# A change to a kernel

A Trainium2 kernel in raw Bass. Each change is traced through the code before it is run; then its result is given, and at the end why.

## The inputs

From the reference program:

~~~python
kernel_name = 'mk_seq_preln_d1_jaxref_r4_e22d92'
~~~

The reference program's inputs, by name, type and shape:

~~~text
L0_attn_x: float32 [4, 2048, 256]
L0_attn_mask: int32 [4, 512]
L0_attn_Wq: float32 [256, 256]
L0_attn_bq: float32 [256]
L0_attn_Wk: float32 [256, 256]
L0_attn_bk: float32 [256]
L0_attn_Wv: float32 [256, 256]
L0_attn_bv: float32 [256]
L0_attn_Wo: float32 [256, 256]
L0_attn_bo: float32 [256]
L0_ffn_router_w: float32 [8, 256]
L0_ffn_w1: float32 [8, 512, 256]
L0_ffn_b1: float32 [8, 512]
L0_ffn_w2: float32 [8, 256, 512]
L0_ffn_b2: float32 [8, 256]
~~~

## The kernel

This version passes the check below. Parts that the changes do not touch are left out, as marked.

~~~python
import math
from contextlib import ExitStack
import concourse.bass as bass
from concourse import mybir
F32, F16, BF16 = mybir.dt.float32, mybir.dt.float16, mybir.dt.bfloat16
I32, U32 = mybir.dt.int32, mybir.dt.uint32
ACT = mybir.ActivationFunctionType
ALU = mybir.AluOpType
AX = mybir.AxisListType
P = 128
B, S, D = 4, 2048, 256
H, HD = 16, 16
E, F = 8, 512
T = B * S
C = 128
STEPS = S // C
KC = D // P
VC = HD + 1
HC = H // KC
PAIRS = H // 2
STACK = 3 * 2 * HD
FC = F // P
MT = 256
CAP = T + MT
NT = (2 * T + E * (MT - 1)) // MT
DUMMY = E * CAP
ROWS = DUMMY + E * MT
ROW = D + 4
TOKEN, PROB1, PROB2, FIRST = range(D, ROW)
WS = 16.0
QS = 0.5
EPS = 1e-5
DEN_EPS = 1e-6 * QS * QS
C_IDENT, C_IOTA8, C_CAPS, C_TRI8, C_TILES = 0, 128, 136, 144, 208
C_POW, C_LN, C_PAD, C_TOKEN, C_END = 280, 284, 285, 287, 287 + STEPS * B
H_TRI, H_ONES, H_END = 0, 128, 256
B_IDENT, B_MASK, B_BLOCK, B_END = 0, P, P + C, P + C + KC * HC * VC
def constants():
# ... lines 39 to 56 left out
    b[:, B_BLOCK:] = np.tile(np.repeat(p[:, None] // HD == np.arange(HC), VC, axis=1), (1, KC))
    return f, h, b
def build(nc, x, wqkvo, bqk, bv, bo, rw, w1, b1, w2, b2, cf, ch, cb, out):
    qk_dram = nc.dram_tensor("qk_parts", (2, 2, 4, P, B * C), F16, kind="Internal").ap()
    xg_dram = nc.dram_tensor("expert_in", (ROWS, ROW), F32, kind="Internal").ap()
    x_steps = x.rearrange("(b i p) d -> i p b d", b=B, p=C)
    out_steps = out[0:T].rearrange("(b i p) d -> i p b d", b=B, p=C)
    with ExitStack() as ctx:
        def sem(name):
            return ctx.enter_context(nc.semaphore(name))
        def sb(name, shape, dt, where=ctx):
            return where.enter_context(nc.sbuf_tensor(name, shape, dt))
        def ps(name):
            return ctx.enter_context(nc.psum_tensor(name, [P, 512], F32))
# ... lines 71 to 74 left out
        cbs = sb("cbs", [P, B_END], BF16)
        b1s = sb("b1s", [P, E * FC], F32)
        table = sb("table", [1, 2, NT], I32)
        tile_expert = sb("tile_expert", [P, NT], F32)
        pads = sb("pads", [P, 2, ROW], F32)
        att = ExitStack()
        kst = sb("kst", [P, 2, PAIRS, B * C], F16, att)
        qst = sb("qst", [P, 2, PAIRS, 2, B * C], F16, att)
        ahl = sb("ahl", [P, 2, 2, H * C], F16, att)
        vhl = sb("vhl", [P, 2, 2, B, H * VC], F16, att)
        v = sb("v", [P, 2, B, H, VC], F32, att)
        qf = sb("qf", [P, 2, 2, B * C], F32, att)
        kf = sb("kf", [P, 2, B * C], F32, att)
        qkhl = sb("qkhl", [P, 2, 4, B * C], F16, att)
        bqks = sb("bqks", [P, 4], F32, att)
        negb = sb("negb", [P, 4], F32, att)
        linb = sb("linb", [P, 4], F32, att)
        bvs = sb("bvs", [P, D], F32, att)
        bos = sb("bos", [P, D], F32, att)
# ... lines 94 to 102 left out
        st2 = sb("st2", [P, B, 6], F32, att)
        mv2 = sb("mv2", [P, B, 2], F32, att)
        ve2 = sb("ve2", [P, B], F32, att)
        rs2 = sb("rs2", [P, B], F32, att)
        xn = sb("xn", [P, B, D], F32, att)
        xT = sb("xT", [P, 2, KC, B * C], F16, att)
        et = sb("et", [P, 2, B * C], F32, att)
        lt = sb("lt", [P, 2, B * C], F32, att)
        kn = sb("kn", [P, B, D], F32, att)
        state = sb("state", [P, B, KC, HC * VC], F32, att)
        ut = sb("ut", [P, KC * HC * VC], F32, att)
        rden = sb("rden", [P, 2, H], F32, att)
        at = sb("at", [P, D], F32, att)
        aT = sb("aT", [P, 2, KC, C], F16, att)
        x1 = sb("x1", [P, B, D], F32, att)
        xn2 = sb("xn2", [P, 2, B, ROW], F32, att)
        xn2T = sb("xn2T", [P, 2, KC, C], F32, att)
        lg = sb("lg", [P, B, E], F32, att)
        mx = sb("mx", [P, B, 8], F32, att)
        ix = sb("ix", [P, B, 8], U32, att)
        ixf = sb("ixf", [P, B, 2], F32, att)
        pd = sb("pd", [P, 2, B], F32, att)
# ... lines 125 to 153 left out
        row_token = sb("row_token", [P, NT, 2], I32, moe)
        to_token = sb("to_token", [P, 2, 2], I32, moe)
        moe.close()
        pF = [ps("pF0"), ps("pF1")]
        pS = [ps("pS0"), ps("pS1")]
        pO = ps("pO")
        pA = ps("pA")
        pU = ps("pU")
        pR = ps("pR")
        ident = cfs[:, C_IDENT:C_IDENT + P]
        block_mask = cbs[:, B_BLOCK:B_END]
        ident16 = cbs[:, B_IDENT:B_IDENT + P]
        mask16 = cbs[:, B_MASK:B_MASK + C].unsqueeze(1).to_broadcast([P, 4, C])
        route_bank = lambda c, b: [pR, pS[0], pS[1], pF[0]][b] if c == STEPS + 1 else pR
        LOGITS, POS = KC * C, KC * C + B * E
        consts_in = sem("consts_in")
        cf_in = sem("cf_in")
        CONSTS = 16 * 7
        passed = {nc.vector.engine: sem("passed_dve"), nc.gpsimd.engine: sem("passed_pool")}
# ... lines 173 to 184 left out
        ln2_st, ln2_mv, ln2_ve, ln2_rs = sem("ln2_st"), sem("ln2_mv"), sem("ln2_ve"), sem("ln2_rs")
        xn_done, xr_in, xr_done = sem("xn_done"), sem("xr_in"), sem("xr_done")
        xT_ps, xT_hi, xT_lo = sem("xT_ps"), sem("xT_hi"), sem("xT_lo")
        qk_ps, qk_neg, qk_lin, qk_f = sem("qk_ps"), sem("qk_neg"), sem("qk_lin"), sem("qk_f")
        qk_hi, qk_lo, qk_out = sem("qk_hi"), sem("qk_lo"), sem("qk_out")
        stack_in = [sem("stack_in0"), sem("stack_in1")]
        v_ps, v_done, v_hi, v_lo = sem("v_ps"), sem("v_done"), sem("v_hi"), sem("v_lo")
        kn_ps, kn_done = sem("kn_ps"), sem("kn_done")
        sc_ps, sc_hi, sc_lo = sem("sc_ps"), sem("sc_hi"), sem("sc_lo")
        o_ps, den_add, den_rec, at_done = sem("o_ps"), sem("den_add"), sem("den_rec"), sem("at_done")
        u_ps, ut_done, state_new = sem("u_ps"), sem("ut_done"), sem("state_new")
        aT_ps, aT_hi, aT_lo, wo_ps = sem("aT_ps"), sem("aT_hi"), sem("aT_lo"), sem("wo_ps")
        x1_done, x1_out = sem("x1_done"), sem("x1_out")
        xn2_done, xn2T_ps, xn2T_done, lg_ps = sem("xn2_done"), sem("xn2T_ps"), sem("xn2T_done"), sem("lg_ps")
        rt = sem("rt")
        top_gap, top_exp = sem("top_gap"), sem("top_exp")
        cnt_done, carry_done, pos_ps = sem("cnt_done"), sem("carry_done"), sem("pos_ps")
        slot_done = sem("slot_done")
        scat_out = [sem("scat_out0"), sem("scat_out1")]
        tot_ps, tail_done, tail_out, tab = sem("tot_ps"), sem("tail_done"), sem("tail_out"), sem("tab")
        TAB = 14
        RT = 11
        def front_of(j, c):
            return 2 * j + c, j + c // 2
        LOOP0, LOOP1 = 5, 15
        END = STEPS + 3
        def iterations(engine, body):
            body(0, 0)
            body(0, 1, back=False)
            body(0, 1, front=False)
            for c in range(2, LOOP0):
                body(0, c)
            with engine.Fori(0, (LOOP1 - LOOP0) // 2) as j:
                for c in (LOOP0, LOOP0 + 1):
                    body(j, c)
            for c in range(LOOP1, END):
                body(0, c)
        def real(j, c):
            return not isinstance(j, int) or 0 <= c < STEPS
# ... lines 224 to 235 left out
        def tiles(engine, body, first=-2):
            for c in range(first, 2):
                body(0, c)
            with engine.Fori(0, (NT - 5) // 2) as j:
                for c in (2, 3):
                    body(j, c)
            for c in range(2 + (NT - 5) // 2 * 2, NT):
                body(0, c)
        def is_tile(j, c):
            return not isinstance(j, int) or 0 <= c < NT
        def feature_rows(m, par):
            return qf[:, par, m] if m < 2 else kf[:, m - 2]
        def carry_wait(engine):
            engine.sem_inc(passed[engine.engine], 1)
# ... lines 250 to 320 left out
            def load(j, c):
                t, th = front_of(j, c)
                if not is_tile(j, c):
                    return
                row = sp.value_load(table[0:1, 0, bass.ds(t, 1)], min_val=0, max_val=ROWS - MT)
                if c >= 2:
                    sp.wait_ge(gt_ps, t - 1)
                    sp.wait_ge(meta, t - 1)
                sp.dma_start(xg[:, c % 2], xg_dram[bass.ds(row, MT), :].rearrange("(s p) d -> p s d", p=P)).then_inc(xg_in[c % 2], 16)
            tiles(sp, load, 0)
        @block.tensor
        def _(pe):
            def split3(out, lhs, rhs, n, first=True):
                terms = [(a, b_, k) for a, b_ in ((0, 0), (0, 1), (1, 0)) for k in range(n)]
                for t, (a, b_, k) in enumerate(terms):
                    mm = nc.tensor.matmul(out, lhs(a, k), rhs(b_, k), start=(t == 0), stop=(t == len(terms) - 1))
                return mm
            def body(j, c, front=True, back=True):
# ... lines 339 to 346 left out
                def x_transposes(k):
                    if k == 0:
                        pe.wait_ge(xn_done, 4 * i + 4)
                    if c >= 1:
                        pe.wait_ge(v_done, 2 * i - 1 + k)
                    for b in range(B):
                        mm = nc.tensor.transpose(pF[k][:, b * C:(b + 1) * C], xn[:, b, k * P:(k + 1) * P], ident)
                    mm.then_inc(xT_ps, 1)
                def project(m):
                    if m == 0:
                        pe.wait_ge(xT_lo, 2 * i + 2)
                    if m >= 2:
                        pe.wait_ge(qk_lin, 4 * i + m - 1)
                    w, k0 = m // 2, (m % 2) * P
                    if c == 0 and m % 2 == 0:
                        pe.wait_ge(wsplit_lo, w + 1)
                    split3(pF[m % 2][:], lambda a, k: was[:, a, w, k, k0:k0 + P], lambda a, k: xT[:, a, k], KC).then_inc(qk_ps, 1)
                def values(n):
                    pe.wait_ge(qk_lin, 4 * i + 3 + n)
                    if c == 0 and n == 0:
                        pe.wait_ge(wsplit_lo, 4)
                    for b in (2 * n, 2 * n + 1):
                        mm = split3(pF[n][:, (b % 2) * D:(b % 2 + 1) * D], lambda a, k: xT[:, a, k, b * C:(b + 1) * C],
                                    lambda a, k: was[:, a, 2, k], KC)
                    mm.then_inc(v_ps, 1)
                def k_rows(n):
                    if n == 0:
                        pe.wait_ge(qk_f, 4 * s + 4)
                        if not first_s:
                            pe.wait_ge(ut_done, 4 * s)
                    else:
                        pe.wait_ge(kn_done, 2 * s + 1)
                    for b in (2 * n, 2 * n + 1):
                        for k in range(KC):
                            c0 = (b % 2) * D + k * P
                            mm = nc.tensor.transpose(pU[:, c0:c0 + P], kf[:, k, b * C:(b + 1) * C], ident)
                    mm.then_inc(kn_ps, 1)
                def scores(b, n):
                    g = 16 * s + 4 * b + n
                    if b == n == 0:
                        pe.wait_ge(stack_in[sp_], 144 * (j + (c - 1) // 2 + 1))
                    if not (first_s and 4 * b + n < 2):
                        pe.wait_ge(sc_lo, g - 1)
                    o = pS[n % 2]
                    nc.tensor.matmul(o[:], ident16, mask16, start=True, stop=False, skip_group_check=True)
                    for e in range(2):
                        pr = 2 * n + e
                        mm = nc.tensor.matmul(o[:, e * 2 * C:(e + 1) * 2 * C], kst[0:STACK, sp_, pr, b * C:(b + 1) * C],
                                              qst[0:STACK, sp_, pr, :, b * C:(b + 1) * C], start=False, stop=(e == 1),
                                              skip_group_check=True)
                    mm.then_inc(sc_ps, 1)
                def attend(b):
                    g = 4 * s + b
                    if first_s:
                        pe.wait_ge(zero_set, 1)
                    else:
                        pe.wait_ge(state_new, 4 * s - 3 + b)
                    if not (first_s and b == 0):
                        pe.wait_ge(at_done, g)
                    for k in range(KC):
                        nc.tensor.matmul(pO[:, k * HC * VC:(k + 1) * HC * VC], qf[:, sp_, k, b * C:(b + 1) * C], state[:, b, k],
                                         start=(k == 0), stop=False, skip_group_check=True)
                    pe.wait_ge(sc_lo, 4 * g + 4)
                    pe.wait_ge(v_lo, s + 1)
                    for h in range(H):
                        for a, b_ in ((0, 0), (0, 1), (1, 0)):
                            mm = nc.tensor.matmul(pO[:, h * VC:(h + 1) * VC], ahl[:, b % 2, a, h * C:(h + 1) * C],
                                                  vhl[:, sp_, b_, b, h * VC:(h + 1) * VC], start=False,
                                                  stop=(h == H - 1 and a == 1), skip_group_check=True)
                    mm.then_inc(o_ps, 1)
                    pe.wait_ge(kn_done, 2 * s + 2)
                    if not (first_s and b == 0):
                        pe.wait_ge(ut_done, g)
                    for k in range(KC):
                        mm = nc.tensor.matmul(pU[:, k * HC * VC:(k + 1) * HC * VC], kn[:, b, k * P:(k + 1) * P],
                                              v[:, sp_, b, k * HC:(k + 1) * HC].rearrange("p h c -> p (h c)"), start=True, stop=True)
                    mm.then_inc(u_ps, 1)
                def out_transpose(s, b):
                    g = 4 * s + b
                    pe.wait_ge(at_done, g + 1)
                    for k in range(KC):
                        mm = nc.tensor.transpose(pA[:, k * C:(k + 1) * C], at[:, k * P:(k + 1) * P], ident)
                    mm.then_inc(aT_ps, 1)
                def out_project(s, b):
                    g = 4 * s + b
                    pe.wait_ge(aT_lo, g + 1)
                    if not (first_s and b == 0):
                        pe.wait_ge(x1_done, g)
                    split3(pA[:, D:2 * D], lambda a, k: aT[:, a, k], lambda a, k: was[:, a, 3, k], KC).then_inc(wo_ps, 1)
                def route_transpose(b):
                    g = 4 * r + b
                    pe.wait_ge(xn2_done, g + 1)
                    if b == 0 and not first_r:
                        pe.wait_ge(slot_done, r)
                    for k in range(KC):
                        mm = nc.tensor.transpose(route_bank(c, b)[:, k * C:(k + 1) * C], xn2[:, c % 2, b, k * P:(k + 1) * P], ident)
                    mm.then_inc(xn2T_ps, 1)
                def route_logits(b):
                    g = 4 * r + b
                    pe.wait_ge(xn2T_done, g + 1)
                    for k in range(KC):
                        mm = nc.tensor.matmul(pR[:, LOGITS + b * E:LOGITS + (b + 1) * E], xn2T[:, b % 2, k], rws[:, k],
                                              start=(k == 0), stop=(k == KC - 1))
                    mm.then_inc(lg_ps, 1)
                def route_positions():
                    pe.wait_ge(cnt_done, q + 1)
# ... lines 453 to 463 left out
                    nc.tensor.matmul(o, chs[:, H_ONES:H_ONES + P], carry[:].unsqueeze(1).to_broadcast([P, B, E]), start=False,
                                     stop=True, skip_group_check=True).then_inc(pos_ps, 1)
                if fr:
                    x_transposes(0)
# ... lines 468 to 505 left out
                    project(3)
                if bk:
                    out_transpose(s, 0)
                    scores(1, 2)
                if ro:
                    route_transpose(0)
                if bk:
                    scores(1, 3)
                    out_project(s, 0)
                    scores(2, 0)
                if ro:
                    route_logits(0)
                    route_transpose(1)
                if bk:
                    attend(1)
                    scores(2, 1)
                if ro:
                    route_logits(1)
                    route_transpose(2)
                if fr:
                    values(0)
                if bk:
                    out_transpose(s, 1)
                    scores(2, 2)
# ... lines 530 to 553 left out
            pe.wait_ge(slot_done, STEPS)
            nc.tensor.matmul(pR[:, 0:E], chs[:, H_ONES:H_ONES + P], carry[:], start=True, stop=True).then_inc(tot_ps, 1)
            def tile(j, c):
                t, th = front_of(j, c)
# ... lines 558 to 571 left out
                def turn():
                    pe.wait_ge(xg_in[c % 2], 16 * (j + (c + 2) // 2 + 1))
                    if c + 2 >= 2:
                        pe.wait_ge(gt_lo, t + 1)
                    for k in range(KC):
                        for s in range(MT // P):
                            mm = nc.tensor.transpose(rows_T[c % 2][:, k * MT + s * P:k * MT + (s + 1) * P],
                                                     xg[:, c % 2, s, k * P:(k + 1) * P], ident)
                    mm.then_inc(gt_ps, 1)
                def second_layer():
                    e = pe.value_load(table[0:1, 1, bass.ds(t, 1)], min_val=0, max_val=E - 1)
                    pe.wait_ge(g_lo, t + 1)
                    if c == 0:
                        pe.wait_ge(w2_lo, W2Q)
                    if c >= 2:
                        pe.wait_ge(y_done, t - 1)
                    for s in range(MT // P):
                        mm = split3(y_bank[c % 2][:, s * D:(s + 1) * D], lambda a, f: ghl[:, c % 2, a, f, s * P:(s + 1) * P],
                                    lambda a, f: w2s[:, a, bass.ds(e, 1), f].rearrange("p e d -> p (e d)"), FC)
                    mm.then_inc(y_ps, 1)
                if is_tile(j, c + 1):
                    hidden_layer()
# ... lines 594 to 600 left out
        def _(act):
            raw = kst[:].bitcast(F32).rearrange("p a b c -> p (a b c)")[:, 0:4 * KC * D]
            act.dma_start(cbs[:], cb).then_inc(consts_in, 16)
            act.dma_start(raw.rearrange("p (w n) -> p w n", w=4 * KC),
                          wqkvo.rearrange("w (k p) n -> p (w k) n", p=P)).then_inc(raw_in, 16)
            def normalise(i, half, first=False):
                if half == 0:
                    act.wait_ge(x_in, 16 * i + 16)
                    act.wait_ge(ln1_sh, i + 1)
                    if not first:
                        act.wait_ge(xT_ps, 2 * i)
                for b in (2 * half, 2 * half + 1):
                    nc.scalar.activation(xn[:, b], xs[:, b], ACT.Identity, bias=sh1[:, b:b + 1], scale=rs1[:, b:b + 1]).then_inc(xn_done, 1)
# ... lines 614 to 621 left out
            def body(j, c, front=True, back=True):
# ... lines 623 to 629 left out
                def kn_rows(n):
                    act.wait_ge(kn_ps, 2 * s + 1 + n)
                    if c >= 2:
                        act.wait_ge(u_ps, 4 * s)
                    nc.scalar.activation(kn[:, 2 * n:2 * n + 2].rearrange("p b d -> p (b d)"), pU[:], ACT.Copy).then_inc(kn_done, 1)
                def score_hi(b, n):
                    g = 16 * s + 4 * b + n
                    act.wait_ge(sc_ps, g + 1)
                    if n == 0 and not (c == 1 and b < 2):
                        act.wait_ge(o_ps, 4 * s + b - 1)
                    nc.scalar.activation(ahl[:, b % 2, 0, n * 4 * C:(n + 1) * 4 * C], pS[n % 2][:], ACT.Relu).then_inc(sc_hi, 1)
                def x_hi(k):
                    act.wait_ge(xT_ps, 2 * i + k + 1)
                    if c >= 1:
                        act.wait_ge(v_ps, 2 * i)
                    nc.scalar.activation(xT[:, 0, k], pF[k][:], ACT.Copy).then_inc(xT_hi, 1)
                def feature_in(m):
                    act.wait_ge(qk_ps, 4 * i + m + 1)
                    if not (c == 0 and m < 2):
                        act.wait_ge(qk_f, 4 * i + m - 1)
                    e_, l_ = et[:, m % 2], lt[:, m % 2]
                    nc.scalar.activation(e_, pF[m % 2][:], ACT.Relu, bias=negb[:, m:m + 1], scale=-1.0 / WS).then_inc(qk_neg, 1)
                    nc.scalar.activation(l_, pF[m % 2][:], ACT.Relu, bias=linb[:, m:m + 1], scale=QS / WS).then_inc(qk_lin, 1)
                def feature_exp(m):
                    e_ = et[:, m % 2]
                    act.wait_ge(qk_neg, 8 * i + 2 * m + 1)
                    nc.scalar.activation(e_, e_, ACT.Exp, bias=cfs[:, C_LN:C_LN + 1], scale=-1.0).then_inc(qk_neg, 1)
                def feature(m):
                    feature_in(m)
                    feature_exp(m)
                def qk_high(m):
                    act.wait_ge(qk_f, 4 * i + m + 1)
                    if c >= 1:
                        act.wait_ge(qk_out, 16 * i)
                    nc.scalar.activation(qkhl[:, 0, m], feature_rows(m, par), ACT.Copy).then_inc(qk_hi, 1)
                def v_high():
                    act.wait_ge(v_done, 2 * i + 2)
                    if c >= 2:
                        act.wait_ge(o_ps, 4 * (i - 1))
                    nc.scalar.activation(vhl[:, par, 0].rearrange("p b n -> p (b n)"),
                                         v[:, par].rearrange("p b h c -> p (b h c)"), ACT.Copy).then_inc(v_hi, 1)
                def row_copy(b):
                    g = 4 * r + b
                    act.wait_ge(xn2T_ps, g + 1)
                    if not (c == 2 and b < 2):
                        act.wait_ge(lg_ps, g - 1)
                    nc.scalar.activation(xn2T[:, b % 2].rearrange("p k n -> p (k n)"), route_bank(c, b)[:, 0:KC * C],
                                         ACT.Copy).then_inc(xn2T_done, 1)
                def out_hi(s, b):
                    g = 4 * s + b
                    act.wait_ge(aT_ps, g + 1)
                    nc.scalar.activation(aT[:, 0].rearrange("p k n -> p (k n)"), pA[:, 0:KC * C], ACT.Copy).then_inc(aT_hi, 1)
                def w1_high():
                    act.wait_ge(w1_in, 16 * i + 16)
                    nc.scalar.activation(w1s[:, 0, bass.ds(i, 1)].rearrange("p i f -> p (i f)"), w1raw[:], ACT.Copy,
                                         scale=WS).then_inc(w1_hi, 1)
# ... lines 686 to 713 left out
                    kn_rows(1)
                if fr:
                    qk_high(0)
                if bk:
                    score_hi(1, 0)
                if fr:
                    feature(2)
                    qk_high(1)
                if bk:
                    score_hi(1, 1)
                if bk:
                    out_hi(s, 0)
                    score_hi(1, 2)
                if ro:
                    row_copy(0)
                if bk:
                    score_hi(1, 3)
                if fr:
                    feature(3)
                    qk_high(2)
                if bk:
                    score_hi(2, 0)
                if ro:
                    row_copy(1)
                if fr:
                    qk_high(3)
                if bk:
                    score_hi(2, 1)
                if ro:
                    row_copy(2)
                if bk:
                    out_hi(s, 1)
                    score_hi(2, 2)
                if ro:
                    row_copy(3)
                if bk:
                    score_hi(2, 3)
                if bk:
                    score_hi(3, 0)
                    score_hi(3, 1)
                if nx:
                    normalise(i + 1, 0)
                if bk:
                    score_hi(3, 2)
                    out_hi(s, 2)
                    score_hi(3, 3)
                if nx:
                    normalise(i + 1, 1)
                if fr:
                    v_high()
                if fr and c < 2:
                    w1_high()
            def w2_high(n):
                act.wait_ge(w2_in[n], 16)
                nc.scalar.activation(w2s[:, 0, n * W2E:(n + 1) * W2E].rearrange("p e f d -> p (e f d)"),
                                     w2raw[:, n * W2E:(n + 1) * W2E].rearrange("p e f d -> p (e f d)"), ACT.Copy,
                                     scale=WS).then_inc(w2_hi, 1)
            iterations(act, body)
            for n in range(2, W2Q):
                w2_high(n)
            def tile(j, c):
                t, _ = front_of(j, c)
                if is_tile(j, c + 1):
# ... lines 777 to 780 left out
                    for f in range(FC):
                        act.wait_ge(h_ps, 2 * t + 3 + f // 2)
                        nc.scalar.activation(g[:, p1, f], hidden[p1][f // 2][:, (f % 2) * MT:(f % 2 + 1) * MT], ACT.Gelu,
                                             bias=b1s[:, bass.ds(e * FC + f, 1)], scale=1.0 / WS).then_inc(gelu, 1)
                if is_tile(j, c + 2):
                    act.wait_ge(gt_ps, t + 3)
                    if c + 2 >= 2:
                        act.wait_ge(h_ps, 2 * t + 2)
                    nc.scalar.activation(gT[:, c % 2, 0], rows_T[c % 2][:], ACT.Copy).then_inc(gt_hi, 1)
                if is_tile(j, c + 1):
                    act.wait_ge(gelu, 4 * t + 8)
                    if c + 1 >= 2:
                        act.wait_ge(y_ps, t)
                    nc.scalar.activation(ghl[:, p1, 0].rearrange("p f n -> p (f n)"), g[:, p1].rearrange("p f n -> p (f n)"),
                                         ACT.Copy).then_inc(g_hi, 1)
            act.wait_ge(tab, TAB)
            tiles(act, tile)
        @block.vector
        def _(dve):
            V = nc.vector
            V.memset(state[:].rearrange("p a b c -> p (a b c)"), 0.0).then_inc(zero_set, 1)
            V.memset(carry[:], 0.0).then_inc(zero_set, 1)
            for par in range(2):
                V.memset(v[:, par].rearrange("p b h c -> p (b h) c")[:, :, HD:VC], 1.0).then_inc(ones_set, 1)
            def norm_moments(i, st, mv, ve, sems):
                dve.wait_ge(sems[0], 4 * i + 4)
                carry_wait(dve)
                for b in range(B):
                    V.bn_aggr(mv[:, b], st[:, b]).then_inc(sems[1], 1)
                dve.wait_ge(sems[1], 4 * i + 4)
                V.tensor_scalar(ve[:], mv[:, :, 1], EPS, None, ALU.add).then_inc(sems[2], 1)
            def stats2(s, b):
                dve.wait_ge(x1_done, 4 * s + b + 1)
                V.bn_stats(st2[:, b], x1[:, b]).then_inc(ln2_st, 1)
            def norm1_stats(i):
                dve.wait_ge(x_in, 16 * i + 16)
                for b in range(B):
                    V.bn_stats(st1[:, b], xs[:, b]).then_inc(ln1_st, 1)
            def norm1_shift(i, first=False):
                dve.wait_ge(ln1_rs, i + 1)
                if not first:
                    dve.wait_ge(xn_done, 4 * i)
                V.scalar_tensor_tensor(sh1[:], mv1[:, :, 0], -1.0, rs1[:], ALU.mult, ALU.mult).then_inc(ln1_sh, 1)
            def body(j, c, front=True, back=True):
# ... lines 825 to 830 left out
                par, sp_, rp, qp = c % 2, (c - 1) % 2, c % 2, (c - 3) % 2
                def score_lo(b, n):
                    dve.wait_ge(sc_hi, 16 * s + 4 * b + n + 1)
                    cols = slice(n * 4 * C, (n + 1) * 4 * C)
                    V.scalar_tensor_tensor(ahl[:, b % 2, 1, cols], pS[n % 2][:], 0.0, ahl[:, b % 2, 0, cols], ALU.max,
                                           ALU.subtract).then_inc(sc_lo, 1)
                def x_lo(k):
                    dve.wait_ge(xT_hi, 2 * i + k + 1)
                    V.tensor_tensor(xT[:, 1, k], pF[k][:], xT[:, 0, k], ALU.subtract).then_inc(xT_lo, 1)
                def norm2_apply(half):
                    if half == 0:
                        dve.wait_ge(ln2_rs, r + 1)
                        if c >= 4:
                            dve.wait_ge(scat_out[rp], 128 * rh)
                    for b in (2 * half, 2 * half + 1):
                        V.tensor_scalar(xn2[:, rp, b, 0:D], x1[:, b], mv2[:, b, 0:1], rs2[:, b:b + 1], ALU.subtract,
                                        ALU.mult).then_inc(xn2_done, 1)
                def attention(b):
                    g = 4 * s + b
                    dve.wait_ge(o_ps, g + 1)
                    o = pO[:, 0:H * VC].rearrange("p (h c) -> p h c", c=VC)
                    V.tensor_scalar(rden[:, 0], o[:, :, HD], DEN_EPS, None, ALU.add).then_inc(den_add, 1)
                    dve.wait_ge(den_add, g + 1)
                    V.reciprocal(rden[:, 1], rden[:, 0]).then_inc(den_rec, 1)
                    dve.wait_ge(den_rec, g + 1)
                    if not (c == 1 and b == 0):
                        dve.wait_ge(aT_ps, g)
                    V.tensor_tensor(at[:].rearrange("p (h c) -> p h c", c=HD), o[:, :, 0:HD],
                                    rden[:, 1].unsqueeze(2).to_broadcast([P, H, HD]), ALU.mult).then_inc(at_done, 1)
                def state_part(b):
                    g = 4 * s + b
                    dve.wait_ge(u_ps, g + 1)
                    if not (c == 1 and b == 0):
                        dve.wait_ge(state_new, g)
                    V.tensor_tensor(ut[:], pU[:, 0:KC * HC * VC], block_mask, ALU.mult).then_inc(ut_done, 1)
                def out_lo(s, b):
                    g = 4 * s + b
                    dve.wait_ge(aT_hi, g + 1)
                    V.tensor_tensor(aT[:, 1].rearrange("p k n -> p (k n)"), pA[:, 0:KC * C], aT[:, 0].rearrange("p k n -> p (k n)"),
                                    ALU.subtract).then_inc(aT_lo, 1)
                def residual(s, b, buffer):
                    g = 4 * s + b
                    dve.wait_ge(wo_ps, g + 1)
                    if b == 0:
                        dve.wait_ge(xr_done, s + 1)
                        if c >= 2:
                            dve.wait_ge(x1_out, 16 * s)
                            dve.wait_ge(xn2_done, 4 * s)
                    V.scalar_tensor_tensor(x1[:, b], pA[:, D:2 * D], 1.0 / WS, xr[:, buffer, b], ALU.mult, ALU.add).then_inc(x1_done, 1)
                    stats2(s, b)
                def values(n):
                    dve.wait_ge(v_ps, 2 * i + 1 + n)
                    if c >= 2 and n == 0:
                        dve.wait_ge(u_ps, 4 * (i - 1))
                    V.scalar_tensor_tensor(v[:, par, 2 * n:2 * n + 2, :, 0:HD],
                                           pF[n][:].rearrange("p (b h c) -> p b h c", b=2, h=H), 1.0 / WS,
                                           bvs[:].rearrange("p (h c) -> p h c", h=H).unsqueeze(1).to_broadcast([P, 2, H, HD]),
                                           ALU.mult, ALU.add).then_inc(v_done, 1)
                links = [0]
                def link(step, ins):
                    links[0] = links[0] % RT + 1
                    ins.then_inc(rt, 1)
                    dve.wait_ge(rt, RT * step + links[0])
                def router():
# ... lines 895 to 902 left out
                    for b in range(B):
                        ins = V.max_index(ix[:, b], mx[:, b], lg[:, b])
                    V.tensor_tensor(pd[:, 0], mx[:, :, 1], mx[:, :, 0], ALU.subtract).then_inc(top_gap, 1)
                    link(r, ins)
                    link(r, V.tensor_copy(ixf[:], ix[:, :, 0:2]))
                    link(r, V.tensor_tensor(oh[:].rearrange("p b t e -> p (b t) e"),
                                            cfs[:, C_IOTA8:C_IOTA8 + E].unsqueeze(1).to_broadcast([P, 2 * B, E]),
                                            ixf[:].rearrange("p b t -> p (b t)").unsqueeze(2).to_broadcast([P, 2 * B, E]), ALU.is_equal))
                    V.tensor_tensor(cnt[:], oh[:, :, 0], oh[:, :, 1], ALU.add).then_inc(cnt_done, 1)
                def row_data():
                    links[0] = 5
                    V.tensor_copy(token_col[:, qp, :, TOKEN], cfs[:, bass.ds(q * B + C_TOKEN, B)])
                    V.tensor_copy(xn2[:, qp, :, FIRST], ixf[:, :, 0])
                    dve.wait_ge(top_exp, q + 1)
                    link(q, V.tensor_scalar(pd[:, 0], pd[:, 1], 1.0, None, ALU.add))
                    link(q, V.reciprocal(pd[:, 0], pd[:, 0]))
                    V.tensor_copy(xn2[:, qp, :, PROB1], pd[:, 0])
                    V.tensor_tensor(xn2[:, qp, :, PROB2], pd[:, 0], pd[:, 1], ALU.mult)
                def router_slots():
                    dve.wait_ge(pos_ps, q + 1)
                    caps = cfs[:, C_CAPS:C_CAPS + E].unsqueeze(1).to_broadcast([P, B, E])
                    link(q, V.tensor_tensor(pos[:], pR[:, POS:POS + B * E].rearrange("p (b e) -> p b e", b=B), caps, ALU.add))
                    link(q, V.tensor_tensor(sel[:], oh[:], pos[:].unsqueeze(2).to_broadcast([P, B, 2, E]), ALU.mult))
                    link(q, V.tensor_reduce(slf[:], sel[:].rearrange("p b t e -> p (b t) e"), AX.X, ALU.add))
                    if c >= 5:
                        dve.wait_ge(scat_out[qp], 128 * qh)
                    V.tensor_copy(cur[:, qp], slf[:]).then_inc(slot_done, 1)
                    with nc.allow_low_precision("counts up to 128 are exact in float16"):
                        link(q, V.tensor_reduce(ctmp[:], cnt[:].rearrange("p b e -> p e b"), AX.X, ALU.add))
                        V.tensor_tensor(carry[:], carry[:], ctmp[:], ALU.add).then_inc(carry_done, 1)
                    assert links[0] == RT, links
                def w1_low():
                    dve.wait_ge(w1_hi, i + 1)
                    V.scalar_tensor_tensor(w1s[:, 1, bass.ds(i, 1)].rearrange("p i f -> p (i f)"), w1raw[:], WS,
                                           w1s[:, 0, bass.ds(i, 1)].rearrange("p i f -> p (i f)"), ALU.mult, ALU.subtract).then_inc(w1_lo, 1)
                if fr:
                    x_lo(0)
# ... lines 940 to 945 left out
                if ro:
                    out_lo(r, 3)
                if ro:
                    residual(r, 2, c % 2)
                if bk:
                    score_lo(0, 1)
                if sc:
                    row_data()
                    router_slots()
                if fr and c >= 2:
                    w1_low()
                if bk:
                    score_lo(0, 2)
                if ro:
                    residual(r, 3, c % 2)
                    norm_moments(r, st2, mv2, ve2, (ln2_st, ln2_mv, ln2_ve))
                if bk:
                    score_lo(0, 3)
                    score_lo(1, 0)
                if bk:
                    attention(0)
                    state_part(0)
                if ro:
                    norm2_apply(0)
                if bk:
                    score_lo(1, 1)
                    out_lo(s, 0)
                    score_lo(1, 2)
                if ro:
# ... lines 975 to 978 left out
                if bk:
                    score_lo(1, 3)
                    residual(s, 0, sp_)
                    score_lo(2, 0)
                if nx:
                    norm1_stats(i + 1)
                if bk:
                    attention(1)
                    state_part(1)
                if nx:
                    norm_moments(i + 1, st1, mv1, ve1, (ln1_st, ln1_mv, ln1_ve))
                if bk:
                    score_lo(2, 1)
                if fr:
                    values(0)
                if bk:
                    out_lo(s, 1)
                    score_lo(2, 2)
                    score_lo(2, 3)
                    residual(s, 1, sp_)
                if nx:
                    norm1_shift(i + 1)
                if bk:
                    score_lo(3, 0)
                    score_lo(3, 1)
                    attention(2)
                    state_part(2)
                    score_lo(3, 2)
                    out_lo(s, 2)
# ... lines 1008 to 1024 left out
            dve.wait_ge(consts_in, CONSTS)
            V.tensor_scalar(negb[:], bqks[:], -1.0, None, ALU.mult).then_inc(bias_prep, 1)
            V.tensor_scalar(linb[:], bqks[:], QS, None, ALU.mult).then_inc(bias_prep, 1)
            raw = kst[:].bitcast(F32).rearrange("p a b c -> p (a b c)")[:, 0:4 * KC * D].rearrange("p (w k n) -> p w k n", w=4, k=KC)
            def attention_weight(w):
                dve.wait_ge(wsplit_hi, w + 1)
                V.scalar_tensor_tensor(was[:, 1, w], raw[:, w], WS, was[:, 0, w], ALU.mult, ALU.subtract).then_inc(wsplit_lo, 1)
            attention_weight(0)
            V.memset(pads[:].rearrange("p s d -> p (s d)"), 0.0)
            def w2_low(n):
                dve.wait_ge(w2_hi, n + 1)
                lot = lambda x: x.rearrange("p e f d -> p (e f d)")
                V.scalar_tensor_tensor(lot(w2s[:, 1, n * W2E:(n + 1) * W2E]), lot(w2raw[:, n * W2E:(n + 1) * W2E]), WS,
                                       lot(w2s[:, 0, n * W2E:(n + 1) * W2E]), ALU.mult, ALU.subtract).then_inc(w2_lo, 1)
            iterations(dve, body)
            done = [0]
            def chain(ins):
                done[0] += 1
                ins.then_inc(tab, 1)
                dve.wait_ge(tab, done[0])
            dve.wait_ge(tot_ps, 1)
            caps = cfs[:, C_CAPS:C_CAPS + E]
            chain(V.tensor_copy(tiles_f[:, 0], pR[:, 0:E]))
            V.tensor_tensor(tails_i[:], tiles_f[0:1, 0], caps[0:1], ALU.add).then_inc(tail_done, 1)
            chain(V.tensor_scalar(tiles_i[:], tiles_f[:, 0], float(MT - 1), None, ALU.add))
            chain(V.tensor_scalar(tiles_i[:], tiles_i[:], int(math.log2(MT)), None, ALU.logical_shift_right))
# ... lines 1051 to 1069 left out
            def tile(j, c):
# ... lines 1071 to 1092 left out
                if is_tile(j, c):
# ... lines 1094 to 1099 left out
                    V.scalar_tensor_tensor(yt[:, c % 2], y_bank[c % 2][:].rearrange("p (s d) -> p s d", s=2), 1.0 / WS,
                                           b2s[:, bass.ds(e, 1)].to_broadcast([P, 2, D]), ALU.mult, ALU.add).then_inc(y_biased, 1)
                    dve.wait_ge(y_biased, t + 1)
                    for s in range(MT // P):
                        weight = row_prob[:, bass.ds(t, 1), s:s + 1].rearrange("p t s -> p (t s)")
                        V.tensor_scalar(yt[:, c % 2, s], yt[:, c % 2, s], weight, None, ALU.mult).then_inc(y_done, 1)
            tiles(dve, tile)
        @block.gpsimd
        def _(pool):
            G = nc.gpsimd
            pool.wait_ge(cf_in, 16)
            def rstd(i, ve, rs, made, done):
                pool.wait_ge(made, i + 1)
                G.tensor_tensor(rs[:], ve[:], cfs[:, C_POW:C_POW + B], ALU.pow).then_inc(done, 1)
            def add_bo(i, c):
                pool.wait_ge(xr_in, 16 * i + 16)
                G.tensor_tensor(xr[:, c % 2], xr[:, c % 2], bos[:].unsqueeze(1).to_broadcast([P, B, D]), ALU.add).then_inc(xr_done, 1)
            def body(j, c, front=True, back=True):
                i, _ = front_of(j, c)
# ... lines 1119 to 1124 left out
                def feature(m):
                    pool.wait_ge(qk_neg, 8 * i + 2 * m + 2)
                    pool.wait_ge(qk_lin, 4 * i + m + 1)
                    if c >= 2 and m == 0:
                        pool.wait_ge(o_ps, 4 * (i - 1))
                    if c >= 1 and m == 2:
                        pool.wait_ge(kn_ps, 2 * i)
                    G.tensor_tensor(feature_rows(m, par), et[:, m % 2], lt[:, m % 2], ALU.add).then_inc(qk_f, 1)
                def low(m):
                    pool.wait_ge(qk_hi, 4 * i + m + 1)
                    G.tensor_tensor(qkhl[:, 1, m], feature_rows(m, par), qkhl[:, 0, m], ALU.subtract).then_inc(qk_lo, 1)
                def state_add(b):
                    g = 4 * s + b
                    pool.wait_ge(ut_done, g + 1)
                    pool.wait_ge(o_ps, g + 1)
                    sb_ = state[:, b].rearrange("p k n -> p (k n)")
                    G.tensor_tensor(sb_, sb_, ut[:], ALU.add).then_inc(state_new, 1)
                def scatter(b):
                    if b == 0:
                        pool.wait_ge(slot_done, q + 1)
                        carry_wait(pool)
                    for t in range(2):
                        G.indirect_dma_start(xg_dram, bass.IndirectOffsetOnAxis(ap=cur[:, qp, 2 * b + t:2 * b + t + 1], axis=0),
                                             xn2[:, qp, b], None).then_inc(scat_out[qp], 16)
                def v_low():
                    pool.wait_ge(v_hi, i + 1)
                    G.tensor_tensor(vhl[:, par, 1].rearrange("p b n -> p (b n)"), v[:, par].rearrange("p b h c -> p (b h c)"),
                                    vhl[:, par, 0].rearrange("p b n -> p (b n)"), ALU.subtract).then_inc(v_lo, 1)
                if nx and c < 2:
                    rstd(i + 1, ve1, rs1, ln1_ve, ln1_rs)
                if fr:
                    feature(0)
                if ro:
                    rstd(r, ve2, rs2, ln2_ve, ln2_rs)
                if fr:
                    feature(1)
                    low(0)
# ... lines 1162 to 1214 left out
def kernel(**inputs):
# ... lines 1216 to 1237 left out
    for name, val in data.items():
        arrays[name] = np.ascontiguousarray(val)
        args.append(nc.dram_tensor(name, arrays[name].shape, mybir.dt.from_np(arrays[name].dtype), kind="ExternalInput").ap())
    args.append(nc.dram_tensor("out", (T + MT, D), F32, kind="ExternalOutput").ap())
# ... lines 1242 to 1245 left out
~~~

## The check

Each version is built for the chip and then run in the instruction-level simulator with its race detector on. The run must end, and the outputs must be finite and agree with the reference within bounds. A version can fail by a data race, a semaphore race, a deadlock, NaN or inf, wrong values, a read of memory that it has not written, or a refusal by the build. The simulator fills memory that was never written with NaN and refuses most reads of bytes that still belong to an earlier tile.

## Change 1, to the kernel above

~~~diff
--- before.py
+++ after.py
@@ -16,6 +16,8 @@
 STEPS = S // C
 KC = D // P
 VC = HD + 1
+VW = VC + HD
+WIDE = H - 1
 HC = H // KC
 PAIRS = H // 2
 STACK = 3 * 2 * HD
@@ -81,7 +83,7 @@
         kst = sb("kst", [P, 2, PAIRS, B * C], F16, att)
         qst = sb("qst", [P, 2, PAIRS, 2, B * C], F16, att)
         ahl = sb("ahl", [P, 2, 2, H * C], F16, att)
-        vhl = sb("vhl", [P, 2, 2, B, H * VC], F16, att)
+        vhl = sb("vhl", [P, 2, B, H, VW], F16, att)
         v = sb("v", [P, 2, B, H, VC], F32, att)
         qf = sb("qf", [P, 2, 2, B * C], F32, att)
         kf = sb("kf", [P, 2, B * C], F32, att)
@@ -112,6 +114,7 @@
         state = sb("state", [P, B, KC, HC * VC], F32, att)
         ut = sb("ut", [P, KC * HC * VC], F32, att)
         rden = sb("rden", [P, 2, H], F32, att)
+        low_sums = sb("low_sums", [P, WIDE, HD], F32, att)
         at = sb("at", [P, D], F32, att)
         aT = sb("aT", [P, 2, KC, C], F16, att)
         x1 = sb("x1", [P, B, D], F32, att)
@@ -160,6 +163,8 @@
         pA = ps("pA")
         pU = ps("pU")
         pR = ps("pR")
+        heads = bass.AP(pO, 0, [list(pO[:].ap[0]), [VW, H], [1, VC]])
+        heads_low = pO[:, 0:WIDE * VW].rearrange("p (h c) -> p h c", c=VW)[:, :, VC:VW]
         ident = cfs[:, C_IDENT:C_IDENT + P]
         block_mask = cbs[:, B_BLOCK:B_END]
         ident16 = cbs[:, B_IDENT:B_IDENT + P]
@@ -191,7 +196,7 @@
         v_ps, v_done, v_hi, v_lo = sem("v_ps"), sem("v_done"), sem("v_hi"), sem("v_lo")
         kn_ps, kn_done = sem("kn_ps"), sem("kn_done")
         sc_ps, sc_hi, sc_lo = sem("sc_ps"), sem("sc_hi"), sem("sc_lo")
-        o_ps, den_add, den_rec, at_done = sem("o_ps"), sem("den_add"), sem("den_rec"), sem("at_done")
+        o_ps, o_low, o_sum, den_add, den_rec, at_done = sem("o_ps"), sem("o_low"), sem("o_sum"), sem("den_add"), sem("den_rec"), sem("at_done")
         u_ps, ut_done, state_new = sem("u_ps"), sem("ut_done"), sem("state_new")
         aT_ps, aT_hi, aT_lo, wo_ps = sem("aT_ps"), sem("aT_hi"), sem("aT_lo"), sem("wo_ps")
         x1_done, x1_out = sem("x1_done"), sem("x1_out")
@@ -404,15 +409,21 @@
                     if not (first_s and b == 0):
                         pe.wait_ge(at_done, g)
                     for k in range(KC):
-                        nc.tensor.matmul(pO[:, k * HC * VC:(k + 1) * HC * VC], qf[:, sp_, k, b * C:(b + 1) * C], state[:, b, k],
+                        nc.tensor.matmul(heads[:, k * HC:(k + 1) * HC], qf[:, sp_, k, b * C:(b + 1) * C],
+                                         state[:, b, k].rearrange("p (h c) -> p h c", c=VC),
                                          start=(k == 0), stop=False, skip_group_check=True)
                     pe.wait_ge(sc_lo, 4 * g + 4)
                     pe.wait_ge(v_lo, s + 1)
                     for h in range(H):
-                        for a, b_ in ((0, 0), (0, 1), (1, 0)):
-                            mm = nc.tensor.matmul(pO[:, h * VC:(h + 1) * VC], ahl[:, b % 2, a, h * C:(h + 1) * C],
-                                                  vhl[:, sp_, b_, b, h * VC:(h + 1) * VC], start=False,
-                                                  stop=(h == H - 1 and a == 1), skip_group_check=True)
+                        high, low = (ahl[:, b % 2, a, h * C:(h + 1) * C] for a in range(2))
+                        width = VW if h < WIDE else VC
+                        nc.tensor.matmul(pO[:, h * VW:h * VW + width], high, vhl[:, sp_, b, h, 0:width], start=False,
+                                         stop=False, skip_group_check=True)
+                        if h >= WIDE:
+                            nc.tensor.matmul(pO[:, h * VW:h * VW + HD], high, vhl[:, sp_, b, h, VC:VW], start=False,
+                                             stop=False, skip_group_check=True)
+                        mm = nc.tensor.matmul(pO[:, h * VW:h * VW + VC], low, vhl[:, sp_, b, h, 0:VC], start=False,
+                                              stop=(h == H - 1), skip_group_check=True)
                     mm.then_inc(o_ps, 1)
                     pe.wait_ge(kn_done, 2 * s + 2)
                     if not (first_s and b == 0):
@@ -512,11 +523,11 @@
                 if bk:
                     scores(1, 3)
                     out_project(s, 0)
-                    scores(2, 0)
                 if ro:
                     route_logits(0)
                     route_transpose(1)
                 if bk:
+                    scores(2, 0)
                     attend(1)
                     scores(2, 1)
                 if ro:
@@ -638,6 +649,12 @@
                     if n == 0 and not (c == 1 and b < 2):
                         act.wait_ge(o_ps, 4 * s + b - 1)
                     nc.scalar.activation(ahl[:, b % 2, 0, n * 4 * C:(n + 1) * 4 * C], pS[n % 2][:], ACT.Relu).then_inc(sc_hi, 1)
+                def low_copy(b):
+                    g = 4 * s + b
+                    act.wait_ge(o_ps, g + 1)
+                    if not (c == 1 and b == 0):
+                        act.wait_ge(o_sum, g)
+                    nc.scalar.activation(low_sums[:], heads_low, ACT.Copy).then_inc(o_low, 1)
                 def x_hi(k):
                     act.wait_ge(xT_ps, 2 * i + k + 1)
                     if c >= 1:
@@ -666,8 +683,8 @@
                     act.wait_ge(v_done, 2 * i + 2)
                     if c >= 2:
                         act.wait_ge(o_ps, 4 * (i - 1))
-                    nc.scalar.activation(vhl[:, par, 0].rearrange("p b n -> p (b n)"),
-                                         v[:, par].rearrange("p b h c -> p (b h c)"), ACT.Copy).then_inc(v_hi, 1)
+                    nc.scalar.activation(vhl[:, par, :, :, 0:VC].rearrange("p b h c -> p (b h) c"),
+                                         v[:, par].rearrange("p b h c -> p (b h) c"), ACT.Copy).then_inc(v_hi, 1)
                 def row_copy(b):
                     g = 4 * r + b
                     act.wait_ge(xn2T_ps, g + 1)
@@ -720,8 +737,8 @@
                     feature(2)
                     qk_high(1)
                 if bk:
+                    low_copy(0)
                     score_hi(1, 1)
-                if bk:
                     out_hi(s, 0)
                     score_hi(1, 2)
                 if ro:
@@ -738,6 +755,7 @@
                 if fr:
                     qk_high(3)
                 if bk:
+                    low_copy(1)
                     score_hi(2, 1)
                 if ro:
                     row_copy(2)
@@ -751,6 +769,7 @@
                 if bk:
                     score_hi(3, 0)
                     score_hi(3, 1)
+                    low_copy(2)
                 if nx:
                     normalise(i + 1, 0)
                 if bk:
@@ -763,6 +782,8 @@
                     v_high()
                 if fr and c < 2:
                     w1_high()
+                if bk:
+                    low_copy(3)
             def w2_high(n):
                 act.wait_ge(w2_in[n], 16)
                 nc.scalar.activation(w2s[:, 0, n * W2E:(n + 1) * W2E].rearrange("p e f d -> p (e f d)"),
@@ -848,14 +869,16 @@
                 def attention(b):
                     g = 4 * s + b
                     dve.wait_ge(o_ps, g + 1)
-                    o = pO[:, 0:H * VC].rearrange("p (h c) -> p h c", c=VC)
-                    V.tensor_scalar(rden[:, 0], o[:, :, HD], DEN_EPS, None, ALU.add).then_inc(den_add, 1)
+                    V.tensor_scalar(rden[:, 0], heads[:, :, HD], DEN_EPS, None, ALU.add).then_inc(den_add, 1)
                     dve.wait_ge(den_add, g + 1)
                     V.reciprocal(rden[:, 1], rden[:, 0]).then_inc(den_rec, 1)
+                    dve.wait_ge(o_low, g + 1)
+                    V.tensor_tensor(heads[:, 0:WIDE, 0:HD], heads[:, 0:WIDE, 0:HD], low_sums[:], ALU.add).then_inc(o_sum, 1)
                     dve.wait_ge(den_rec, g + 1)
+                    dve.wait_ge(o_sum, g + 1)
                     if not (c == 1 and b == 0):
                         dve.wait_ge(aT_ps, g)
-                    V.tensor_tensor(at[:].rearrange("p (h c) -> p h c", c=HD), o[:, :, 0:HD],
+                    V.tensor_tensor(at[:].rearrange("p (h c) -> p h c", c=HD), heads[:, :, 0:HD],
                                     rden[:, 1].unsqueeze(2).to_broadcast([P, H, HD]), ALU.mult).then_inc(at_done, 1)
                 def state_part(b):
                     g = 4 * s + b
@@ -952,16 +975,16 @@
                 if sc:
                     row_data()
                     router_slots()
+                if bk:
+                    score_lo(0, 2)
+                if ro:
+                    residual(r, 3, c % 2)
+                    norm_moments(r, st2, mv2, ve2, (ln2_st, ln2_mv, ln2_ve))
+                if bk:
+                    score_lo(0, 3)
+                    score_lo(1, 0)
                 if fr and c >= 2:
                     w1_low()
-                if bk:
-                    score_lo(0, 2)
-                if ro:
-                    residual(r, 3, c % 2)
-                    norm_moments(r, st2, mv2, ve2, (ln2_st, ln2_mv, ln2_ve))
-                if bk:
-                    score_lo(0, 3)
-                    score_lo(1, 0)
                 if bk:
                     attention(0)
                     state_part(0)
@@ -985,16 +1008,16 @@
                 if bk:
                     attention(1)
                     state_part(1)
+                    score_lo(2, 1)
                 if nx:
                     norm_moments(i + 1, st1, mv1, ve1, (ln1_st, ln1_mv, ln1_ve))
-                if bk:
-                    score_lo(2, 1)
-                if fr:
-                    values(0)
                 if bk:
                     out_lo(s, 1)
                     score_lo(2, 2)
                     score_lo(2, 3)
+                if fr:
+                    values(0)
+                if bk:
                     residual(s, 1, sp_)
                 if nx:
                     norm1_shift(i + 1)
@@ -1148,8 +1171,9 @@
                                              xn2[:, qp, b], None).then_inc(scat_out[qp], 16)
                 def v_low():
                     pool.wait_ge(v_hi, i + 1)
-                    G.tensor_tensor(vhl[:, par, 1].rearrange("p b n -> p (b n)"), v[:, par].rearrange("p b h c -> p (b h c)"),
-                                    vhl[:, par, 0].rearrange("p b n -> p (b n)"), ALU.subtract).then_inc(v_lo, 1)
+                    parts = vhl[:, par].rearrange("p b h c -> p (b h) c")
+                    G.tensor_tensor(parts[:, :, VC:VW], v[:, par].rearrange("p b h c -> p (b h) c")[:, :, 0:HD],
+                                    parts[:, :, 0:HD], ALU.subtract).then_inc(v_lo, 1)
                 if nx and c < 2:
                     rstd(i + 1, ve1, rs1, ln1_ve, ln1_rs)
                 if fr:
~~~

### Trace

1. The diff, hunk by hunk.
 - Constants: `VW` = 17+16 = 33, `WIDE` = 15.
 - `vhl`: from [P,2,2,B,272] to [P,2,B,H,33] F16.
 - `low_sums`: new [P,15,16] F32 in `att`.
 - `heads`, `heads_low`: new views of bank `pO`.
 - Semaphores `o_low`, `o_sum`: new.
 - `attend`: head pitch 33; one matmul gives high·(v high | v low) for 15 heads, and head 15 is split.
 - PE: `scores(2, 0)` moves behind `route_logits(0)` and `route_transpose(1)`.
 - ACT: `low_copy(0..3)` is added at four places; `v_high` writes strided `vhl`.
 - DVE: `attention` adds `low_sums` into `pO`; `w1_low`, `score_lo(2, 1)` and `values(0)` move.
 - Pool: `v_low` writes 16 low columns, not 17.

2. Bounds and space. The last `heads` column is 15·33+16 = 511, inside the 512 fp32 columns of one bank. `heads_low` covers 0:495, taking columns 17..32 of each of 15 heads. The wide matmul of head 14 spans 462..494, and head 15 spans 495..511. `vhl` goes from 8704 to 8448 bytes and `low_sums` adds 960, a net of 704 bytes per partition. No total can be formed from the printed lines, and the growth is small.

3. Written bits in `pO`: could the low columns accumulate stale data? The k=0 matmul has `start=(k == 0)`, which clears the bits of the whole bank and writes heads 0..7. The k=1 matmul meets clear bits and overwrites heads 8..15. For h=0 the wide matmul adds onto columns 0..16 and meets clear bits in 17..32, so it overwrites those. The Trainium skill's PSUM page states exactly this choice, column by column. Head 15 has all its bits set before its three adds. The old sums left in the low columns by the previous b are replaced after the next clear. Closed by the k=0 start.

4. Arithmetic. Formerly each head took high·hi, high·lo and low·hi. Now columns 0..16 hold the state term, high·hi and low·hi, while columns 17..32 hold high·lo. `V.tensor_tensor(heads[:, 0:WIDE, 0:HD], ..., low_sums[:], ALU.add)` puts the latter back for heads 0..14, and head 15 adds it in the bank. The dropped low part of column 16 was 1.0 − fp16(1.0) = 0, so the denominator is unchanged. It is read from `heads[:, :, HD]`, which the addition does not touch.

5. Who writes `vhl`? `v_high` fills columns 0:17 of all 4·16 heads, and b and h merge because their steps are 528 and 33. `v_low` waits `v_hi` and fills 17:33. `attend` waits `v_lo` at s+1 before reading 0:33, so both parts exist. Reuse of a parity: `act.wait_ge(o_ps, 4 * (i - 1))` means every attend through step i−2 has completed, and step i−2 was the last reader of that parity. Closed.

6. Operands. The DVE addition has one PSUM input and one SBUF input and writes fp32 to PSUM. The ACT copy reads PSUM and writes SBUF. Pool touches only SBUF. The state matmul has [P,8,17] on both sides, 136 columns in one bank. All are legal by the engine rules.

7. Reuse of `low_sums` and `pO`. First trip s=0, b=0: `low_copy(0)` waits `o_ps` 1, then increments `o_low` to 1; DVE waits `o_low` 1, adds, raises `o_sum` to 1, waits for it, and then makes `at`. At b=1, `low_copy(1)` waits `o_sum` 1 before overwriting. In a middle trip, s=7, b=2, g=30: the waits are `o_ps` 31, `o_sum` 30, `o_low` 31. Last, s=15, b=3: g=63, with waits 64, 63, 64. PE starts the next bank contents only after `at_done` g+1, which lies behind both the copy and the addition. Each new semaphore has a single producer, so no other increment can satisfy a wait.

8. May ACT and DVE touch `pO` at once? `low_copy` waits `o_ps` g+1, and so does `V.tensor_scalar(rden[:, 0], heads[:, :, HD], ...)`. Nothing orders these two reads of one bank. Their columns are disjoint (17..32 against 16) and neither writes. The Trainium skill's PSUM page counts reads against reads by different engines in one bank and quadrant as a collision on the chip. Whether the check's detector counts a pair with no writer is not shown by the printed lines. Elsewhere a second engine waits, as `score_lo` does on `sc_hi`. The later DVE write waits `o_low`, so no read/write pair is exposed. This stays a real risk.

9. Deadlock around b=0. `attention(0)` now needs ACT to get past `feature(2)` and `qk_high(1)`. PE issues `project(3)` before `out_transpose(s, 0)`, the first printed PE wait on `at_done` of b=0. Pool's printed order has `feature(0)`, `rstd(r, ...)`, `feature(1)`; that `rstd` needs `norm_moments(r, ...)`, which precedes `attention(0)` on DVE. `low_copy(0)` itself needs `o_ps`, raised before the `kn_done` wait in `attend`. The printed lines show no cycle.

10. b=1 and the moved `scores(2, 0)`. `route_logits(0)` needs `row_copy(0)`, earlier on ACT than `score_hi(2, 0)`; `route_transpose(1)` needs `norm2_apply(0)`, which follows `attention(0)` and `state_part(0)`. So `scores(2, 0)` can still issue. `low_copy(1)` follows `qk_high(3)`, which needs Pool's `feature(3)`. Would Pool put `state_add(1)` ahead of that? Lines 1162 to 1214 are left out, so it cannot be settled.

11. b=2 and b=3. `low_copy(2)` follows `score_hi(3, 1)`, and DVE runs `score_lo(3, 1)` before `attention(2)`; these agree. `low_copy(3)` follows `v_high`, which needs `values(1)` on DVE. The order of `values(1)` and `attention(3)` lies in left-out lines 1008 to 1024. `normalise(i + 1, 1)` also precedes it, and the `norm1_shift` that feeds it comes before `attention(2)`.

12. The moved DVE work. `w1_low` now sits after `score_lo(1, 0)`; none of the passed items waits on `w1_lo`. `values(0)` comes after `score_lo(2, 3)`: the printed PE scores and transposes wait on `sc_lo` and `at_done`, while `v_done` is waited for by the next `x_transposes`. `score_lo(2, 1)` needs `scores(2, 1)`, which directly follows `attend(1)`. `norm_moments` keeps its own waits. No printed cycle appears.

13. Could the shifted `att` addresses collide with early `moe` writes? The overlay and its loads are partly left out, so no overlap is established.

14. Weighing. Values, bits, counts and slot reuse close. What remains is the unordered read pair in `pO` of step 8, and queue orders in left-out lines (steps 10, 11). The riskiest new access is the in-place DVE write to `pO`; `dve.wait_ge(o_low, g + 1)` orders it behind ACT's read, and `at_done` holds PE off. The forecast is a pass, with a bank conflict or a stall as the alternatives.

Verdict before the run: it passes the check (chance of passing: 66 in 100).

### Result

The version failed with a data race.

~~~text
PsumBankConflict: PSUM bank conflict (core 0): Activation READ(pO) and the earlier DVE READ(pO) both use PSUM bank 4, partitions 0-31, and nothing orders them: the earlier instruction is DVE instruction #59 and engine Activation is only synchronized with DVE instructions through #57.
Prior Instruction I-7214 : DVE TensorScalarPtr wait:S[o_ps]>=1 out=[dt.float32@rden_set:[[32, 128], [1, 16]]] in=[dt.float32@pO_set+16:[[512, 128], [33, 16]], 0.00000025] op0=AluOpType.add reverse0=False op1=AluOpType.bypass reverse1=False apply_transpose=False is_tensor_scalar_addr=False is_scalar_tensor_tensor=False is_tensor_tensor_scan=False negate_second_output=False  update:S[den_add]++1
Current Instruction I-5623 : ACT Activation wait:S[o_ps]>=1 out=[dt.float32@low_sums_set:[[240, 128], [1, 240]]] in=[dt.float32@pO_set+17:[[512, 128], [33, 15], [1, 16]], 0, 1, 0] func=ActivationFunctionType.Copy  update:S[o_low]++1
~~~

## Trying a fix

Step 8 found this pair: the `rden` read at `pO_set+16` is DVE #59, `low_copy` at `pO_set+17` is Activation's read, both only behind `o_ps` 1. Activation knows DVE through #57, so bank 4 is unordered. `attention` must wait `o_low` before its first `pO` read.

~~~diff
--- before.py
+++ after.py
@@ -870,8 +870,8 @@
                     g = 4 * s + b
                     dve.wait_ge(o_ps, g + 1)
+                    dve.wait_ge(o_low, g + 1)
                     V.tensor_scalar(rden[:, 0], heads[:, :, HD], DEN_EPS, None, ALU.add).then_inc(den_add, 1)
                     dve.wait_ge(den_add, g + 1)
                     V.reciprocal(rden[:, 1], rden[:, 0]).then_inc(den_rec, 1)
-                    dve.wait_ge(o_low, g + 1)
                     V.tensor_tensor(heads[:, 0:WIDE, 0:HD], heads[:, 0:WIDE, 0:HD], low_sums[:], ALU.add).then_inc(o_sum, 1)
                     dve.wait_ge(den_rec, g + 1)
~~~

Every DVE access to `pO` in `attention` now follows Activation's copy of the same g, and the next copy follows `at_done` through PE. Counts and space stay as they were. `low_copy` waits neither `den_add` nor `den_rec`, so advancing a wait that already stood in `attention` closes no new cycle. The risk left is a fault that the first one hid, likely a stall or race resting on left-out queue order; a pass is the more probable end. Chance of passing: 85 in 100.

The patched version passed the check.

The pass confirms that the denominator read and the ACT copy were the pair at fault, and it meets no stall. The patched version was not run on a chip. The patch cures the fault by order and keeps the whole change. It gives up the overlap of the `rden` read and the reciprocal with the copy. A wait on `den_add` in `low_copy` would also order the two reads; no run tried it.

## Why change 1 failed

The deciding rule is on the Trainium skill's PSUM page: two engines on one bank and quadrant collide, two reads included, whatever the columns. Before the change DVE was the one reader of the attention sums in `pO`, and `o_ps` and `at_done` kept it apart from PE's writes. Those two counts never had to order a reader against another reader.

A chip would be harmed if the reads overlap: the page measured ScalarE-read with VectorE-read raising `PSUM_COLLISION` on 20 of 20 executes, and it says that colliding readers mostly get wrong data. This kernel on a chip: not run.

The trace in hindsight. Step 8 left its pair open with "Whether the check's detector counts a pair with no writer is not shown by the printed lines." Step 14 then forecast a pass over it, and it called the in-place DVE write the riskiest new access, although that write was ordered and the denominator read was not. The assumption was that a pair of reads might be exempt. The page cited in step 8 includes reads against reads and disjoint columns. That, with the two equal `o_ps` waits, was enough to rank the race first.

Step 8's "The later DVE write waits `o_low`, so no read/write pair is exposed" is right, but in the failing version that wait stands after the denominator read and so orders nothing for it.

Step 7 holds for reuse and for the addition, yet it does not order the copy against the denominator read of the same `b`. The stalls suspected in steps 10 and 11 were not met: the patched version keeps the same queue orders and passes.

To carry over. When a change adds a second engine's read of a PSUM bank in the same 32-partition quadrant, check that the two engines' accesses are ordered with each other, not only both behind the matmul; disjoint columns and the absence of a writer do not excuse the pair.
